# A change to a kernel

A Trainium2 kernel in raw Bass. Each change is traced through the code before it is run; then its result is given, and at the end why.

## The inputs

The reference program's inputs, by name, type and shape:

~~~text
x: float32 [2, 512, 512]
ctx_512: float32 [2, 1024, 128]
g_xattn: float32 [1]
g_ffn: float32 [1]
L0_xattn_Wq: float32 [2048, 512]
L0_xattn_w_kc_q: float32 [16, 128, 384]
L0_xattn_w_kc_kv: float32 [16, 128, 128]
L0_xattn_W_qr: float32 [16, 384, 64]
L0_xattn_W_kr: float32 [16, 128, 64]
L0_xattn_Wo: float32 [512, 2048]
L0_ffn_w1: float32 [2048, 512]
L0_ffn_g1: float32 [512]
L0_ffn_w2: float32 [2048, 512]
L0_ffn_g2: float32 [512]
L0_ffn_w3: float32 [512, 2048]
L0_ffn_g3: float32 [2048]
~~~

## The kernel

This version passes the check below. Parts that the changes do not touch are left out, as marked.

~~~python
from contextlib import ExitStack
import numpy as np
import concourse.bass as bass
from concourse import mybir
ALU = mybir.AluOpType
ACT = mybir.ActivationFunctionType
F32 = mybir.dt.float32
F32R = mybir.dt.float32r
BF16 = mybir.dt.bfloat16
FP8 = mybir.dt.float8e4
I32 = mybir.dt.int32
AX_X = mybir.AxisListType.X
P = 128
BATCH, SEQ, DIM = 2, 512, 512
LCTX, DC = 1024, 128
HEADS, HK, DCQ, R = 16, 128, 384, 64
FF = 2048
TOK = BATCH * SEQ
TT = TOK // P
ST = SEQ // P
LT = LCTX // P
DT = DIM // P
QT = DCQ // P
PAIRS = HEADS // 2
UNITS = 2 * HEADS
NF = 512
WPARTS = 4
WHALF = FF // 2
LN_EPS = 1e-05
RMS_EPS = 1e-08
QMAX = 127.0
MAGIC = 1.5 * 2.0 ** 23
ATANH_HALF = 0.5493061443340549
SCORE_STEP = {0: 0, 1: 1, 3: 2, 4: 3}
EXP_STEP = {s + 1: t for s, t in SCORE_STEP.items()}
INV_STEP = {s + 2: t for s, t in SCORE_STEP.items()}
PV_STEP = [[(1, 6)], [(1, 7)], [], [(0, 0), (0, 1)], [(0, 2)], [(0, 3)], [(0, 4)], [(0, 5)]]
ET_RING = 4
CTX_STEP = 2
WEIGHT_STEPS = {0: (3,), 1: (4,), 3: (0, 3, 6, 7)}
SIDE_STEPS = [(0, 1, 2, 4, 5, 6, 7), (1, 2, 3, 5, 6, 7), (0, 1, 2, 4, 5, 6, 7), (2, 5)]
# ... lines 42 to 53 left out
PROLOGUE_TASKS = [("m",), ("a",), ("k", 0, 0), ("k", 0, 1), ("q", 0), ("k", 1, 0), ("k", 1, 1)]
def orders(first, last):
    seq = [t for w in range(4) for _, t in sorted(side_tasks(w, first, last).items())]
    skip = ST if first else 0
    return {t: i + skip for i, t in enumerate(seq)}
ORDER = {"first": orders(True, False), "mid": orders(False, False), "last": orders(False, True)}
SIDE_PER_PAIR = len(ORDER["mid"])
SIDE_BASE = len(PROLOGUE_TASKS) - ST
HI_KINDS = ("q", "k", "b")
HI_ORDER = {v: {t: i for i, t in enumerate([t for t in o if t[0] in HI_KINDS])} for v, o in ORDER.items()}
HI_PER_PAIR = len(HI_ORDER["mid"])
HI_BASE = sum(t[0] in HI_KINDS for t in PROLOGUE_TASKS)
def side_index(p, variant, task):
    return SIDE_PER_PAIR * p + (SIDE_BASE + ORDER[variant][task])
def hi_index(p, variant, task):
    return HI_PER_PAIR * p + (HI_BASE + HI_ORDER[variant][task])
LN_VAR_DONE = 3
ROPE_DONE = 5
def build(nc, A):
    with ExitStack() as ctx:
        def sb(name, shape, dt=F32):
            return ctx.enter_context(nc.sbuf_tensor(name, shape, dt))
        def pst(name, shape, dt=F32):
            return ctx.enter_context(nc.psum_tensor(name, shape, dt))
        def sem(name):
            return ctx.enter_context(nc.semaphore(name))
# ... lines 80 to 82 left out
        wq8 = sb("wq8", [P, 3 * WPARTS, FF], FP8)
        E = sb("E", [P, 2, ST, LCTX])
# ... lines 85 to 90 left out
        g_tanh = small[:, 59:61]
# ... lines 92 to 100 left out
        def sa(name, shape, dt=F32):
            return att.enter_context(nc.sbuf_tensor(name, shape, dt))
# ... lines 103 to 130 left out
        qn12 = sb("qn12", [P, 2, 2, DIM], BF16)
        q12T = sb("q12T", [P, 2, 2, DT, P], BF16)
        y_f = sb("y_f", [P, 2, DIM])
        yg = sb("yg", [P, 2, 2, DIM])
        junk = sb("junk", [P, FF + DIM])
        sil = sb("sil", [P, 2, NF])
        h_f = sb("h_f", [P, 2, FF])
        hg = sb("hg", [P, 2, FF])
        qn3 = sb("qn3", [P, 2, FF], BF16)
        q3T = sb("q3T", [P, 2, FF // P, P], BF16)
        identb = sb("identb", [P, P], BF16)
        fs = sb("fs", [P, 128])
        f_atanh = fs[:, 0:3]
        f_scr = fs[:, 3:21]
        f_w127 = fs[:, 21:24]
        y_ms = fs[:, 24:26]
        y_rms = fs[:, 26:28]
        y_am = fs[:, 28:32]
        y_fac = fs[:, 32:36]
        y_deq = fs[:, 36:40]
        h_ms = fs[:, 40:42]
        h_rms = fs[:, 42:44]
        h_am4 = fs[:, 44:52]
        h_am = fs[:, 52:54]
        h_fac = fs[:, 54:56]
        h_deq = fs[:, 56:58]
        magic = fs[:, 58:59]
        f_mhalf = fs[:, 59:61]
        ln2_mv = fs[:, 64:80].rearrange("p (t c) -> p t c", c=2)
        ln2_rstd = fs[:, 80:88]
        ln2_eps = fs[:, 88:96]
        g_bc = E[:, 0, :, :].rearrange("p a b -> p (a b)")
        g12 = g_bc[:, 0:2 * DIM].rearrange("p (k d) -> p k d", k=2)
        g3 = g_bc[:, 2 * DIM:2 * DIM + FF]
# ... lines 165 to 167 left out
        ps_side = pst("ps_side", [P, NF])
        ps_s4 = ps_s[:, :, :].rearrange("p a (b c) -> p (a b) c", c=NF)
# ... lines 170 to 175 left out
        ld_qw, ld_kr, ld_bw, ld_g = (sem(n) for n in ("ld_qw", "ld_kr", "ld_bw", "ld_g"))
# ... lines 177 to 182 left out
        side_done, side_hi, side_freed = sem("side_done"), sem("side_hi"), sem("side_freed")
# ... lines 184 to 188 left out
        pool_passed, pe_passed = sem("pool_passed"), sem("pe_passed")
# ... lines 190 to 196 left out
        LAST_SIDE = SIDE_PER_PAIR * 7 + SIDE_BASE + len(ORDER["last"])
        def is0(p):
            return isinstance(p, int) and p == 0
        def next_unit(p, w):
            return (p, w + 1) if w < 3 else (p + 1, 0)
        def keys_index(p, variant, w):
            nw = (w + 1) % 4
            if nw == 1:
                if is0(p):
                    return len(PROLOGUE_TASKS) - 1
                return SIDE_PER_PAIR * p + (SIDE_BASE - SIDE_PER_PAIR + ORDER["mid"][("k", 1, 1)])
            return side_index(p, variant, ("k", 3, 1) if nw == 3 else ("q", nw // 2))
        y_ready, yg_ready, yam_ready, yms_ready, yms_scaled, yrms_ready, yfac_chain, q12_ready = (
            sem(n) for n in ("y_ready", "yg_ready", "yam_ready", "yms_ready", "yms_scaled", "yrms_ready",
                             "yfac_chain", "q12_ready"))
        t12_done, q12T_ready, gate_done, up_done, sil_done, h_done, hg_done, ham_ready = (
            sem(n) for n in ("t12_done", "q12T_ready", "gate_done", "up_done", "sil_done", "h_done", "hg_done",
                             "ham_ready"))
        hms_ready, hms_scaled, hrms_ready, hfac_chain, hround_done, q3_ready, t3_done, q3T_ready = (
            sem(n) for n in ("hms_ready", "hms_scaled", "hrms_ready", "hfac_chain", "hround_done", "q3_ready",
                             "t3_done", "q3T_ready"))
        mm3_done, out_done, stored, ffn_chain, atanh_dve, atanh_act, ln2_var, ln2_done = (
            sem(n) for n in ("mm3_done", "out_done", "stored", "ffn_chain", "atanh_dve", "atanh_act", "ln2_var",
                             "ln2_done"))
        HC = FF // NF
        YCH, HCH = 4, 4
        def ffn_steps(step, loop):
            step(-1, 1, prep=True)
            step(0, 0, mm=True, prep=True)
            step(1, 1, mm=True, prep=True, quant=True)
            step(2, 0, mm=True, prep=True, quant=True, out=True)
            with loop(1, 3) as j:
                for k in (1, 2):
                    step(2 * j + k, k % 2, mm=True, prep=True, quant=True, out=True)
            step(7, 1, mm=True, quant=True, out=True)
            step(8, 0, quant=True, out=True)
            step(9, 1, out=True)
        def x_tile(t):
            return x_sb[:, bass.ds(t, 1), :].rearrange("p o d -> p (o d)")
        def ffn_sp(sp):
            sp.wait_ge(et_done, LT * (UNITS - 1))
            sp.dma_start(g12[:, 0, :], A["g1"].partition_broadcast(P)).then_inc(ld_g, 16)
            sp.dma_start(g12[:, 1, :], A["g2"].partition_broadcast(P)).then_inc(ld_g, 16)
            sp.dma_start(g3, A["g3"].partition_broadcast(P)).then_inc(ld_g, 16)
            with sp.Fori(0, TT) as t:
                sp.wait_ge(out_done, t + 1)
                sp.dma_start(out_dram[:, bass.ds(t, 1), :], x_sb[:, bass.ds(t, 1), :]).then_inc(stored, 16)
            sp.wait_ge(stored, 16 * TT)
        def ffn_pool(pool):
            pool.wait_ge(ln2_var, 1)
            nc.gpsimd.tensor_tensor(ln2_rstd, ln2_eps, minus_half, ALU.pow).then_inc(ln2_done, 1)
            def inv_root(ms, scaled_sem, ready_sem, n, out, t):
                pool.sem_inc(pool_passed, 1)
                nc.gpsimd.tensor_scalar(ms, ms, 1.0 / n, RMS_EPS, ALU.mult, ALU.add).then_inc(scaled_sem, 1)
                pool.wait_ge(scaled_sem, t + 1)
                nc.gpsimd.tensor_tensor(out, ms, minus_half[:, 0:1], ALU.pow).then_inc(ready_sem, 1)
            def step(t, k, mm=False, prep=False, quant=False, out=False):
                for c in range(HC if mm else 1):
                    if mm:
                        cols = slice(c * NF, (c + 1) * NF)
                        if c == 0:
                            pool.wait_ge(ld_g, 48)
                            if not (isinstance(t, int) and t < 2):
                                pool.wait_ge(q3_ready, t - 1)
                        pool.wait_ge(h_done, 4 * t + (c + 1))
                        nc.gpsimd.tensor_tensor(hg[:, k, cols], h_f[:, k, cols], g3[:, cols], ALU.mult).then_inc(hg_done, 1)
                    if prep and c == 0:
                        pool.wait_ge(yms_ready, t + 2)
                        inv_root(y_ms[:, 1 - k:2 - k], yms_scaled, yrms_ready, DIM, y_rms[:, 1 - k:2 - k], t + 1)
                if mm:
                    pool.wait_ge(hms_ready, t + 1)
                    inv_root(h_ms[:, k:k + 1], hms_scaled, hrms_ready, FF, h_rms[:, k:k + 1], t)
            ffn_steps(step, pool.Fori)
        def ffn_pe(pe):
            pe.wait_ge(w_taken, 48)
            t12 = ps_ctx[:, :].bitcast(BF16).rearrange("p (i c s) -> p i c s", i=2, c=DT)
            t3 = ps_et[:, :, :].rearrange("p a b -> p (a b)").bitcast(BF16).rearrange("p (a c s) -> p a c s", a=2, c=8)
            def step(t, k, mm=False, prep=False, quant=False, out=False):
                for c in range(HC if mm else 0):
                    cols = slice(c * NF, (c + 1) * NF)
                    pe.wait_ge(q12T_ready, t + 1)
                    if not (isinstance(t, int) and t == 0 and c < 2):
                        pe.wait_ge(h_done, 4 * t + (c - 1))
                    pe.sem_inc(pe_passed, 1)
                    for i, done in ((0, gate_done), (1, up_done)):
                        for d in range(DT):
                            last = nc.tensor.matmul(ps_s4[:, 2 * i + c % 2, :], q12T[:, k, i, d, :],
                                                    wq8[:, DT * i + d, cols], start=(d == 0), stop=(d == DT - 1))
                        last.then_inc(done, 1)
                if prep:
                    pe.wait_ge(q12_ready, t + 2)
                    if not (isinstance(t, int) and t < 0):
                        pe.wait_ge(q12T_ready, t + 1)
                    for i in range(2):
                        for d in range(DT):
                            last = nc.tensor.transpose(t12[:, i, d, :], qn12[:, 1 - k, i, d * P:(d + 1) * P], identb[:, :])
                    last.then_inc(t12_done, 1)
                if out:
                    pe.wait_ge(q3_ready, t - 1)
                    if not (isinstance(t, int) and t < 3):
                        pe.wait_ge(q3T_ready, 2 * t - 4)
                    for a in range(2):
                        for c in range(8):
                            last = nc.tensor.transpose(t3[:, a, c, :], qn3[:, k, (8 * a + c) * P:(8 * a + c + 1) * P], identb[:, :])
                        last.then_inc(t3_done, 1)
                    pe.wait_ge(q3T_ready, 2 * t - 2)
                    if not (isinstance(t, int) and t < 3):
                        pe.wait_ge(out_done, t - 2)
                    pe.sem_inc(pe_passed, 1)
                    for f in range(FF // P):
                        last = nc.tensor.matmul(ps_side[:, :], q3T[:, k, f, :], wq8[:, 2 * DT + f // 4, (f % 4) * NF:(f % 4 + 1) * NF],
                                                start=(f == 0), stop=(f == FF // P - 1))
                    last.then_inc(mm3_done, 1)
            ffn_steps(step, pe.Fori)
        def ffn_act(act):
            act.wait_ge(atanh_dve, 4)
            nc.scalar.activation(f_scr[:, 3:6], f_scr[:, 0:3], ACT.Ln).then_inc(atanh_act, 1)
            act.wait_ge(atanh_dve, 5)
            nc.scalar.activation(f_scr[:, 6:9], f_atanh, ACT.Tanh).then_inc(atanh_act, 1)
            t12 = ps_ctx[:, :].bitcast(BF16)
            t3 = ps_et[:, :, :].rearrange("p a b -> p (a b)").bitcast(BF16).rearrange("p (a c) -> p a c", a=2)
            def step(t, k, mm=False, prep=False, quant=False, out=False):
                def silu(c):
                    act.wait_ge(gate_done, 4 * t + (c + 1))
                    nc.scalar.activation(sil[:, c % 2, :], ps_s4[:, c % 2, :], ACT.Silu,
                                         scale=y_deq[:, 2 * k:2 * k + 1]).then_inc(sil_done, 1)
                if mm:
                    silu(0)
                if prep:
                    if not (isinstance(t, int) and t < 0):
                        act.wait_ge(yms_ready, t + 1)
                    act.wait_ge(y_ready, t + 2)
                    nc.scalar.activation(junk[:, FF:], y_f[:, 1 - k, :], ACT.Square,
                                         accum_out=y_ms[:, 1 - k:2 - k]).then_inc(yms_ready, 1)
                if mm:
                    silu(1)
                    silu(2)
                if quant:
                    act.wait_ge(hfac_chain, HCH * t)
                    nc.scalar.activation(hg[:, 1 - k, :], hg[:, 1 - k, :], ACT.Identity, bias=magic,
                                         scale=h_fac[:, 1 - k:2 - k]).then_inc(hround_done, 1)
                if mm:
                    silu(3)
                if prep:
                    act.wait_ge(t12_done, t + 2)
                    copy_act(q12T[:, 1 - k, :, :, :].rearrange("p i c s -> p (i c s)"), t12).then_inc(q12T_ready, 1)
                if out:
                    for a in range(2):
                        act.wait_ge(t3_done, 2 * t + (a - 3))
                        copy_act(q3T[:, k, 8 * a:8 * a + 8, :].rearrange("p c s -> p (c s)"), t3[:, a, :]).then_inc(q3T_ready, 1)
                if mm:
                    if not (isinstance(t, int) and t < 1):
                        act.wait_ge(hms_ready, t)
                    act.wait_ge(h_done, 4 * t + 4)
                    nc.scalar.activation(junk[:, 0:FF], h_f[:, k, :], ACT.Square, accum_out=h_ms[:, k:k + 1]).then_inc(hms_ready, 1)
            ffn_steps(step, act.Fori)
        def ffn_dve(dve):
            count = [0]
            def link(ins):
                count[0] += 1
                ins.then_inc(ffn_chain, 1)
                dve.wait_ge(ffn_chain, count[0])
            one_m, arg = f_scr[:, 9:12], f_scr[:, 0:3]
            nc.vector.tensor_copy(identb[:, :], ident[:, :])
# ... lines 361 to 365 left out
            nc.vector.tensor_scalar(f_scr[:, 15:18], w_mean, 1.0, None, ALU.add).then_inc(atanh_dve, 1)
            dve.wait_ge(atanh_dve, 3)
            nc.vector.tensor_tensor(arg, f_scr[:, 15:18], f_scr[:, 12:15], ALU.mult).then_inc(atanh_dve, 1)
            for t in range(TT):
                last = nc.vector.bn_stats(ln_st[:, t, :], x_sb[:, t, :])
# ... lines 371 to 373 left out
            link(last)
            nc.vector.tensor_scalar(ln2_eps, ln2_mv[:, :, 1], LN_EPS, None, ALU.add).then_inc(ln2_var, 1)
            dve.wait_ge(atanh_act, 1)
            nc.vector.tensor_scalar(f_atanh, f_scr[:, 3:6], 0.5, None, ALU.mult).then_inc(atanh_dve, 1)
            link(nc.vector.tensor_tensor(f_scr[:, 15:18], f_scr[:, 15:18], one_m, ALU.mult))
            link(nc.vector.reciprocal(f_scr[:, 12:15], f_scr[:, 15:18]))
            dve.wait_ge(atanh_act, 2)
            link(nc.vector.tensor_tensor(f_scr[:, 6:9], w_mean, f_scr[:, 6:9], ALU.subtract))
            link(nc.vector.tensor_tensor(f_scr[:, 6:9], f_scr[:, 6:9], f_scr[:, 12:15], ALU.mult))
            link(nc.vector.tensor_tensor(f_atanh, f_atanh, f_scr[:, 6:9], ALU.add))
            link(nc.vector.tensor_scalar(f_atanh, f_atanh, 1.0 / QMAX, None, ALU.mult))
            link(nc.vector.tensor_scalar(f_w127, f_atanh, g_tanh[:, 1:2], None, ALU.mult))
            dve.wait_ge(ln2_done, 1)
            dve.wait_ge(ld_g, 48)
            def step(t, k, mm=False, prep=False, quant=False, out=False):
                n = 1 - k
                def product(c):
                    cols = slice(c * NF, (c + 1) * NF)
                    if c == 0 and not (isinstance(t, int) and t < 2):
                        dve.wait_ge(hms_ready, t - 1)
                        dve.wait_ge(hg_done, 4 * t - 4)
                    dve.wait_ge(up_done, 4 * t + (c + 1))
                    dve.wait_ge(sil_done, 4 * t + (c + 1))
                    nc.vector.scalar_tensor_tensor(h_f[:, k, cols], ps_s4[:, 2 + c % 2, :], y_deq[:, 2 * k + 1:2 * k + 2],
                                                   sil[:, c % 2, :], ALU.mult, ALU.mult).then_inc(h_done, 1)
                def chunk_max(c):
                    dve.wait_ge(hg_done, 4 * t + (c + 1))
                    nc.vector.tensor_reduce(h_am4[:, 4 * k + c:4 * k + c + 1], hg[:, k, c * NF:(c + 1) * NF], AX_X,
                                            ALU.max, apply_absolute_value=True).then_inc(ham_ready, 1)
                def prep_norm():
                    if not (isinstance(t, int) and t < 1):
                        dve.wait_ge(yms_ready, t)
                    nc.vector.tensor_scalar(y_f[:, n, :], x_tile(t + 1), fs[:, bass.ds(2 * t + 66, 1)],
                                            fs[:, bass.ds(t + 81, 1)], ALU.subtract, ALU.mult).then_inc(y_ready, 1)
                    dve.wait_ge(y_ready, t + 2)
                    nc.vector.tensor_tensor(yg[:, n, 0, :], y_f[:, n, :], g12[:, 0, :], ALU.mult)
                    nc.vector.tensor_tensor(yg[:, n, 1, :], y_f[:, n, :], g12[:, 1, :], ALU.mult).then_inc(yg_ready, 1)
                    dve.wait_ge(yg_ready, t + 2)
                    nc.vector.tensor_reduce(y_am[:, 2 * n:2 * n + 2], yg[:, n, :, :], AX_X, ALU.max,
                                            apply_absolute_value=True).then_inc(yam_ready, 1)
                def scales(am, rms, fac, deq, weight, chain, at):
                    def chained(i, ins):
                        ins.then_inc(chain, 1)
                        dve.wait_ge(chain, at + (i + 1))
                    chained(0, nc.vector.tensor_scalar(am, am, rms, 1e-4, ALU.mult, ALU.max))
                    chained(1, nc.vector.reciprocal(fac, am))
                    nc.vector.tensor_tensor(deq, am, weight, ALU.mult)
                    chained(2, nc.vector.tensor_scalar(fac, fac, rms, QMAX, ALU.mult, ALU.mult))
                def prep_quant():
                    dve.wait_ge(yrms_ready, t + 2)
                    dve.wait_ge(yam_ready, t + 2)
                    if not (isinstance(t, int) and t < 1):
                        dve.wait_ge(h_done, 4 * t)
                    scales(y_am[:, 2 * n:2 * n + 2], y_rms[:, n:n + 1], y_fac[:, 2 * n:2 * n + 2], y_deq[:, 2 * n:2 * n + 2],
                           f_atanh[:, 0:2], yfac_chain, YCH * t + YCH)
                    for i in range(2):
                        last = nc.vector.tensor_scalar(yg[:, n, i, :], yg[:, n, i, :], y_fac[:, 2 * n + i:2 * n + i + 1], MAGIC,
                                                       ALU.mult, ALU.add)
                    last.then_inc(yfac_chain, 1)
                    dve.wait_ge(yfac_chain, YCH * t + 2 * YCH)
                    nc.vector.tensor_scalar(qn12[:, n, :, :], yg[:, n, :, :], MAGIC, QMAX, ALU.subtract, ALU.min)\
                        .then_inc(q12_ready, 1)
                if mm:
                    product(0)
                if prep:
                    prep_norm()
                if mm:
                    product(1)
                    chunk_max(0)
                if quant:
                    dve.wait_ge(hrms_ready, t)
                    dve.wait_ge(ham_ready, 4 * t)
                    if not (isinstance(t, int) and t < 3):
                        dve.wait_ge(out_done, t - 2)
                    nc.vector.tensor_reduce(h_am[:, n:n + 1], h_am4[:, 4 * n:4 * n + 4], AX_X, ALU.max).then_inc(hfac_chain, 1)
                    dve.wait_ge(hfac_chain, HCH * t - (HCH - 1))
                    scales(h_am[:, n:n + 1], h_rms[:, n:n + 1], h_fac[:, n:n + 1], h_deq[:, n:n + 1], f_w127[:, 2:3],
                           hfac_chain, HCH * t - (HCH - 1))
                if mm:
                    product(2)
                    chunk_max(1)
                if prep:
                    prep_quant()
                if mm:
                    product(3)
                    chunk_max(2)
                if quant:
                    dve.wait_ge(hround_done, t)
                    if not (isinstance(t, int) and t < 3):
                        dve.wait_ge(t3_done, 2 * t - 4)
                    nc.vector.tensor_scalar(qn3[:, n, :], hg[:, n, :], MAGIC, QMAX, ALU.subtract, ALU.min).then_inc(q3_ready, 1)
                if mm:
                    chunk_max(3)
                if out:
                    dve.wait_ge(mm3_done, t - 1)
                    x = x_tile(t - 2)
                    nc.vector.scalar_tensor_tensor(x, ps_side[:, :], h_deq[:, k:k + 1], x, ALU.mult, ALU.add).then_inc(out_done, 1)
            ffn_steps(step, dve.Fori)
        def load_qw(sp, p):
            sp.dma_start(wq_s[:, :, :], A["wq"][bass.ds(p, 1)].rearrange("o h k d -> k (o h) d")).then_inc(ld_qw, 16)
            sp.dma_start(wkcq_s[:, :, :, :], A["wkcqT"][bass.ds(p, 1)].rearrange("o q h t k -> q (o h) t k")).then_inc(ld_qw, 16)
            sp.dma_start(wqr_s[:, :, :, :], A["wqr"][bass.ds(p, 1)].rearrange("o q h t r -> q (o h) t r")).then_inc(ld_qw, 16)
        def load_kr(sp, p):
            sp.dma_start(wkr_s[:, :, :], A["wkr"][bass.ds(p, 1)].rearrange("o h d r -> d (o h) r")).then_inc(ld_kr, 16)
        def sp_pair(sp, p, variant, part):
            if variant != "last":
                sp.wait_ge(side_done, 2 if is0(p) else SIDE_PER_PAIR * p + (SIDE_BASE - SIDE_PER_PAIR + ORDER["mid"][("a",)] + 1))
                load_qw(sp, p + 1)
                sp.wait_ge(wk_ready, 2 * p + 2)
# ... lines 483 to 508 left out
        def pool_unit(pool, p, w):
            for t in range(ST):
                e = E[:, w % 2, t, :]
                k = (w % 2) * ST + t
                pool.wait_ge(inv_done, 16 * p + (4 * w + t + 1))
                pool.sem_inc(pool_passed, 1)
                nc.gpsimd.tensor_scalar(e, e, rowinv[:, k:k + 1], 1.0, ALU.mult, ALU.mult).then_inc(scaled, 1)
        def pool_pair(pool, p, last=False):
            for w in range(4 - last):
                pool_unit(pool, *next_unit(p, w))
# ... lines 519 to 534 left out
        def side_matmuls(pe, p, variant, task, at=None):
# ... lines 536 to 674 left out
        def copy_act(out, in_):
            return nc.scalar.activation(out, in_, ACT.Copy)
        def side_high(act, p, variant, task, at=None):
# ... lines 678 to 690 left out
        def wk_high(act, h, ready):
            act.wait_ge(ld_kr, ready)
            copy_act(wk_hi[:, h, :, :], wkr_s[:, h, :].rearrange("p (o r) -> p o r", o=1).broadcast_to([P, 2, R]))\
                .then_inc(wkhi_ready, 1)
        def exp_tile(act, p, w, t):
            act.wait_ge(max_done, 16 * p + (4 * w + t + 1))
            k = (w % 2) * ST + t
            nc.scalar.activation(E[:, w % 2, t, :], ps_s[:, t % 2, :], ACT.Exp, bias=negmax[:, k:k + 1],
                                 accum_out=rowsum[:, k:k + 1]).then_inc(exp_done, 1)
        def ctx_high(act, p, w):
            act.wait_ge(pv_done, 32 * p + (8 * w + 8))
            copy_act(ctx_hi[:, w % 2, :], ps_ctx[:, :]).then_inc(ctxhi_done, 1)
        def sum_half(act, p, g, part):
            j, half = divmod(g, 2)
            if not (is0(p) and g == 0):
                act.wait_ge(w_taken, 6 * p + g)
            act.wait_ge(ld_w[half], 48 * p + 16 * (j + 1))
            at = part * 2 + (8 * j + half)
            nc.scalar.activation(w_neg[:, :], w_stage[:, half, :], ACT.Abs, accum_out=w_sum[:, bass.ds(at, 1)])\
                .then_inc(w_taken, 1)
# ... lines 711 to 763 left out
        def lo_part(out, full, hi):
            return nc.vector.tensor_tensor(out, full, hi.bitcast(F32), ALU.subtract)
        def side_low(dve, p, variant, task, at=None, hi_at=None):
# ... lines 767 to 790 left out
        def wk_low(dve, h, ready):
            dve.wait_ge(wkhi_ready, ready)
            nc.vector.tensor_tensor(wk_lo[:, h, :, :], wkr_s[:, h, :].rearrange("p (o r) -> p o r", o=1).broadcast_to([P, 2, R]),
                                    wk_hi[:, h, :, :].bitcast(F32), ALU.subtract).then_inc(wk_ready, 1)
        def max_tile(dve, p, w, t):
            dve.wait_ge(scores_done, 16 * p + (4 * w + t + 1))
            k = (w % 2) * ST + t
            nc.vector.tensor_reduce(negmax[:, k:k + 1], ps_s[:, t % 2, :], AX_X, ALU.max, negate=True).then_inc(max_done, 1)
        def inv_tile(dve, p, w, t):
            dve.wait_ge(exp_done, 16 * p + (4 * w + t + 1))
            k = (w % 2) * ST + t
            nc.vector.reciprocal(rowinv[:, k:k + 1], rowsum[:, k:k + 1]).then_inc(inv_done, 1)
        def ctx_low(dve, p, w):
            dve.wait_ge(ctxhi_done, 4 * p + (w + 1))
            lo_part(ctx_lo[:, w % 2, :], ps_ctx[:, :], ctx_hi[:, w % 2, :]).then_inc(ctx_done, 1)
        wq8_words = wq8[:, :, :].rearrange("p a b -> p (a b)").bitcast(I32)
        def quant_start(dve, p, g):
            j, half = divmod(g, 2)
            dve.wait_ge(w_taken, 6 * p + g)
            dve.wait_ge(ld_w[half], 48 * p + 16 * (j + 1))
            nc.vector.tensor_scalar(w_neg[:, :], w_stage[:, half, :], w_nthr[:, j:j + 1], None, ALU.is_lt)\
                .then_inc(w_neg_ready, 1)
        def quant_end(dve, p, g, part):
            j, half = divmod(g, 2)
            nc.vector.scalar_tensor_tensor(w_tern[:, :], w_stage[:, half, :], w_thr[:, j:j + 1], w_neg[:, :],
                                           ALU.is_gt, ALU.subtract, saturate=False).then_inc(w_tern_ready, 1)
            dve.wait_ge(w_tern_ready, 6 * p + (g - 24 + 1))
            at = part * (FF // 4) + (j * WPARTS * FF // 4 + half * WHALF // 4)
            nc.vector.tensor_copy(wq8_words[:, bass.ds(at, WHALF // 4)], w_tern[:, :].bitcast(I32)).then_inc(w_taken, 1)
# ... lines 820 to 847 left out
        def _(dve):
            count = [0]
            def link(ins):
                count[0] += 1
                ins.then_inc(dve_pro, 1)
                dve.wait_ge(dve_pro, count[0])
# ... lines 854 to 904 left out
            dve.wait_ge(thr_chain, 1)
            nc.vector.tensor_scalar(w_mean, w_mean, 1.0 / (DIM * FF), None, ALU.mult).then_inc(thr_chain, 1)
            dve.wait_ge(thr_chain, 2)
            nc.vector.tensor_scalar(w_thr, w_mean, RMS_EPS, ATANH_HALF, ALU.add, ALU.mult)
            nc.vector.tensor_scalar(w_nthr, w_mean, RMS_EPS, -ATANH_HALF, ALU.add, ALU.mult).then_inc(thr_chain, 1)
            dve.wait_ge(thr_chain, 3)
            with dve.Fori(4, 7) as p:
# ... lines 912 to 914 left out
            for s in range(ST):
                dve.wait_ge(side_done, LAST_SIDE + s + 1)
                x = x_sb[:, ST + s, :]
                nc.vector.scalar_tensor_tensor(x, ps_side[:, :], g_tanh[:, 0:1], x, ALU.mult, ALU.add).then_inc(side_freed, 1)
            ffn_dve(dve)
def trig_tables():
    inv_freq = (np.float32(1.0) / np.float32(10000.0) ** (np.arange(0, DC, 2, dtype=np.float32) / np.float32(DC))).astype(np.float32)
    freqs = np.arange(LCTX, dtype=np.float32)[:, None] * inv_freq[None, :]
    cos = np.repeat(np.cos(freqs), 2, axis=-1)
    sin = np.repeat(np.sin(freqs), 2, axis=-1)
    sin[:, :DC // 2] *= -1
    return np.stack([cos, sin]).astype(np.float32)
def kernel(**inputs):
# ... lines 928 to 949 left out
    aps = {k[3:]: nc.dram_tensor(k, v.shape, mybir.dt.from_np(v.dtype), kind="ExternalInput").ap() for k, v in arrays.items()}
    aps["out"] = nc.dram_tensor("out", (TOK, DIM), F32, kind="ExternalOutput").ap()
# ... lines 952 to 955 left out
~~~

## The check

Each version is built for the chip and then run in the instruction-level simulator with its race detector on. The run must end, and the outputs must be finite and agree with the reference within bounds. A version can fail by a data race, a semaphore race, a deadlock, NaN or inf, wrong values, a read of memory that it has not written, or a refusal by the build. The simulator fills memory that was never written with NaN and refuses most reads of bytes that still belong to an earlier tile.

## Change 1, to the kernel above

~~~diff
--- before.py
+++ after.py
@@ -158,7 +158,8 @@
         f_mhalf = fs[:, 59:61]
         ln2_mv = fs[:, 64:80].rearrange("p (t c) -> p t c", c=2)
         ln2_rstd = fs[:, 80:88]
-        ln2_eps = fs[:, 88:96]
+        ln2_nbias = fs[:, 88:96]
+        ln2_eps = fs[:, 96:104]
         g_bc = E[:, 0, :, :].rearrange("p a b -> p (a b)")
         g12 = g_bc[:, 0:2 * DIM].rearrange("p (k d) -> p k d", k=2)
         g3 = g_bc[:, 2 * DIM:2 * DIM + FF]
@@ -206,28 +207,32 @@
                     return len(PROLOGUE_TASKS) - 1
                 return SIDE_PER_PAIR * p + (SIDE_BASE - SIDE_PER_PAIR + ORDER["mid"][("k", 1, 1)])
             return side_index(p, variant, ("k", 3, 1) if nw == 3 else ("q", nw // 2))
-        y_ready, yg_ready, yam_ready, yms_ready, yms_scaled, yrms_ready, yfac_chain, q12_ready = (
+        y_ready, yg_ready, yam_ready, yms_ready, yms_scaled, yrms_ready, yfac_chain, q12_ready, ydeq_ready = (
             sem(n) for n in ("y_ready", "yg_ready", "yam_ready", "yms_ready", "yms_scaled", "yrms_ready",
-                             "yfac_chain", "q12_ready"))
+                             "yfac_chain", "q12_ready", "ydeq_ready"))
         t12_done, q12T_ready, gate_done, up_done, sil_done, h_done, hg_done, ham_ready = (
             sem(n) for n in ("t12_done", "q12T_ready", "gate_done", "up_done", "sil_done", "h_done", "hg_done",
                              "ham_ready"))
-        hms_ready, hms_scaled, hrms_ready, hfac_chain, hround_done, q3_ready, t3_done, q3T_ready = (
+        hms_ready, hms_scaled, hrms_ready, hfac_chain, hround_done, q3_ready, t3_done, et_free = (
             sem(n) for n in ("hms_ready", "hms_scaled", "hrms_ready", "hfac_chain", "hround_done", "q3_ready",
-                             "t3_done", "q3T_ready"))
-        mm3_done, out_done, stored, ffn_chain, atanh_dve, atanh_act, ln2_var, ln2_done = (
-            sem(n) for n in ("mm3_done", "out_done", "stored", "ffn_chain", "atanh_dve", "atanh_act", "ln2_var",
-                             "ln2_done"))
+                             "t3_done", "et_free"))
+        hdeq_ready = sem("hdeq_ready")
+        mm3_done, side_read, stored, ffn_chain, atanh_dve, atanh_act, ln2_var, ln2_done, ln2_bias = (
+            sem(n) for n in ("mm3_done", "side_read", "stored", "ffn_chain", "atanh_dve", "atanh_act", "ln2_var",
+                             "ln2_done", "ln2_bias"))
         HC = FF // NF
-        YCH, HCH = 4, 4
+        HCH = 4
+        TURN_AT, T3_AT = 0, (1, 2)
+        SIDE_READ0, ET_FREE0 = 1, 2
         def ffn_steps(step, loop):
-            step(-1, 1, prep=True)
-            step(0, 0, mm=True, prep=True)
-            step(1, 1, mm=True, prep=True, quant=True)
-            step(2, 0, mm=True, prep=True, quant=True, out=True)
+            step(-2, 0, norm=True)
+            step(-1, 1, norm=True, turn=True)
+            step(0, 0, mm=True, norm=True, turn=True)
+            step(1, 1, mm=True, norm=True, turn=True, quant=True)
             with loop(1, 3) as j:
-                for k in (1, 2):
-                    step(2 * j + k, k % 2, mm=True, prep=True, quant=True, out=True)
+                for k in (0, 1):
+                    step(2 * j + k, k, mm=True, norm=True, turn=True, quant=True, out=True)
+            step(6, 0, mm=True, turn=True, quant=True, out=True)
             step(7, 1, mm=True, quant=True, out=True)
             step(8, 0, quant=True, out=True)
             step(9, 1, out=True)
@@ -239,30 +244,34 @@
             sp.dma_start(g12[:, 1, :], A["g2"].partition_broadcast(P)).then_inc(ld_g, 16)
             sp.dma_start(g3, A["g3"].partition_broadcast(P)).then_inc(ld_g, 16)
             with sp.Fori(0, TT) as t:
-                sp.wait_ge(out_done, t + 1)
+                sp.wait_ge(side_read, t + (SIDE_READ0 + 1))
                 sp.dma_start(out_dram[:, bass.ds(t, 1), :], x_sb[:, bass.ds(t, 1), :]).then_inc(stored, 16)
             sp.wait_ge(stored, 16 * TT)
         def ffn_pool(pool):
             pool.wait_ge(ln2_var, 1)
             nc.gpsimd.tensor_tensor(ln2_rstd, ln2_eps, minus_half, ALU.pow).then_inc(ln2_done, 1)
+            pool.wait_ge(ld_g, 48)
             def inv_root(ms, scaled_sem, ready_sem, n, out, t):
                 pool.sem_inc(pool_passed, 1)
                 nc.gpsimd.tensor_scalar(ms, ms, 1.0 / n, RMS_EPS, ALU.mult, ALU.add).then_inc(scaled_sem, 1)
                 pool.wait_ge(scaled_sem, t + 1)
                 nc.gpsimd.tensor_tensor(out, ms, minus_half[:, 0:1], ALU.pow).then_inc(ready_sem, 1)
-            def step(t, k, mm=False, prep=False, quant=False, out=False):
+            def step(t, k, mm=False, norm=False, turn=False, quant=False, out=False):
                 for c in range(HC if mm else 1):
                     if mm:
                         cols = slice(c * NF, (c + 1) * NF)
-                        if c == 0:
-                            pool.wait_ge(ld_g, 48)
-                            if not (isinstance(t, int) and t < 2):
-                                pool.wait_ge(q3_ready, t - 1)
+                        if c == 0 and not (isinstance(t, int) and t < 2):
+                            pool.wait_ge(q3_ready, t - 1)
                         pool.wait_ge(h_done, 4 * t + (c + 1))
                         nc.gpsimd.tensor_tensor(hg[:, k, cols], h_f[:, k, cols], g3[:, cols], ALU.mult).then_inc(hg_done, 1)
-                    if prep and c == 0:
-                        pool.wait_ge(yms_ready, t + 2)
-                        inv_root(y_ms[:, 1 - k:2 - k], yms_scaled, yrms_ready, DIM, y_rms[:, 1 - k:2 - k], t + 1)
+                    if norm and c == 0:
+                        if not (isinstance(t, int) and t < 0):
+                            pool.wait_ge(q12_ready, t + 1)
+                        pool.wait_ge(y_ready, t + 3)
+                        for i in range(2):
+                            nc.gpsimd.tensor_tensor(yg[:, k, i, :], y_f[:, k, :], g12[:, i, :], ALU.mult).then_inc(yg_ready, 1)
+                        pool.wait_ge(yms_ready, t + 3)
+                        inv_root(y_ms[:, k:k + 1], yms_scaled, yrms_ready, DIM, y_rms[:, k:k + 1], t + 2)
                 if mm:
                     pool.wait_ge(hms_ready, t + 1)
                     inv_root(h_ms[:, k:k + 1], hms_scaled, hrms_ready, FF, h_rms[:, k:k + 1], t)
@@ -271,37 +280,38 @@
             pe.wait_ge(w_taken, 48)
             t12 = ps_ctx[:, :].bitcast(BF16).rearrange("p (i c s) -> p i c s", i=2, c=DT)
             t3 = ps_et[:, :, :].rearrange("p a b -> p (a b)").bitcast(BF16).rearrange("p (a c s) -> p a c s", a=2, c=8)
-            def step(t, k, mm=False, prep=False, quant=False, out=False):
-                for c in range(HC if mm else 0):
-                    cols = slice(c * NF, (c + 1) * NF)
-                    pe.wait_ge(q12T_ready, t + 1)
-                    if not (isinstance(t, int) and t == 0 and c < 2):
-                        pe.wait_ge(h_done, 4 * t + (c - 1))
-                    pe.sem_inc(pe_passed, 1)
-                    for i, done in ((0, gate_done), (1, up_done)):
-                        for d in range(DT):
-                            last = nc.tensor.matmul(ps_s4[:, 2 * i + c % 2, :], q12T[:, k, i, d, :],
-                                                    wq8[:, DT * i + d, cols], start=(d == 0), stop=(d == DT - 1))
-                        last.then_inc(done, 1)
-                if prep:
-                    pe.wait_ge(q12_ready, t + 2)
-                    if not (isinstance(t, int) and t < 0):
+            def step(t, k, mm=False, norm=False, turn=False, quant=False, out=False):
+                for c in range(HC):
+                    if mm:
+                        cols = slice(c * NF, (c + 1) * NF)
                         pe.wait_ge(q12T_ready, t + 1)
-                    for i in range(2):
-                        for d in range(DT):
-                            last = nc.tensor.transpose(t12[:, i, d, :], qn12[:, 1 - k, i, d * P:(d + 1) * P], identb[:, :])
-                    last.then_inc(t12_done, 1)
+                        if not (isinstance(t, int) and t == 0 and c < 2):
+                            pe.wait_ge(h_done, 4 * t + (c - 1))
+                        pe.sem_inc(pe_passed, 1)
+                        for i, done in ((0, gate_done), (1, up_done)):
+                            for d in range(DT):
+                                last = nc.tensor.matmul(ps_s4[:, 2 * i + c % 2, :], q12T[:, k, i, d, :],
+                                                        wq8[:, DT * i + d, cols], start=(d == 0), stop=(d == DT - 1))
+                            last.then_inc(done, 1)
+                    if turn and c == TURN_AT:
+                        pe.wait_ge(q12_ready, t + 2)
+                        if not (isinstance(t, int) and t < 0):
+                            pe.wait_ge(q12T_ready, t + 1)
+                        for i in range(2):
+                            for d in range(DT):
+                                last = nc.tensor.transpose(t12[:, i, d, :], qn12[:, 1 - k, i, d * P:(d + 1) * P], identb[:, :])
+                        last.then_inc(t12_done, 1)
+                    if out and c in T3_AT:
+                        a = T3_AT.index(c)
+                        if a == 0:
+                            pe.wait_ge(q3_ready, t - 1)
+                        pe.wait_ge(et_free, 2 * t + (a - 3 + ET_FREE0))
+                        for b in range(8):
+                            last = nc.tensor.transpose(t3[:, a, b, :], qn3[:, k, (8 * a + b) * P:(8 * a + b + 1) * P], identb[:, :])
+                        last.then_inc(t3_done, 1)
                 if out:
-                    pe.wait_ge(q3_ready, t - 1)
-                    if not (isinstance(t, int) and t < 3):
-                        pe.wait_ge(q3T_ready, 2 * t - 4)
-                    for a in range(2):
-                        for c in range(8):
-                            last = nc.tensor.transpose(t3[:, a, c, :], qn3[:, k, (8 * a + c) * P:(8 * a + c + 1) * P], identb[:, :])
-                        last.then_inc(t3_done, 1)
-                    pe.wait_ge(q3T_ready, 2 * t - 2)
-                    if not (isinstance(t, int) and t < 3):
-                        pe.wait_ge(out_done, t - 2)
+                    pe.wait_ge(et_free, 2 * t + (ET_FREE0 - 2))
+                    pe.wait_ge(side_read, t + (SIDE_READ0 - 2))
                     pe.sem_inc(pe_passed, 1)
                     for f in range(FF // P):
                         last = nc.tensor.matmul(ps_side[:, :], q3T[:, k, f, :], wq8[:, 2 * DT + f // 4, (f % 4) * NF:(f % 4 + 1) * NF],
@@ -313,37 +323,37 @@
             nc.scalar.activation(f_scr[:, 3:6], f_scr[:, 0:3], ACT.Ln).then_inc(atanh_act, 1)
             act.wait_ge(atanh_dve, 5)
             nc.scalar.activation(f_scr[:, 6:9], f_atanh, ACT.Tanh).then_inc(atanh_act, 1)
+            act.wait_ge(ln2_bias, 1)
             t12 = ps_ctx[:, :].bitcast(BF16)
             t3 = ps_et[:, :, :].rearrange("p a b -> p (a b)").bitcast(BF16).rearrange("p (a c) -> p a c", a=2)
-            def step(t, k, mm=False, prep=False, quant=False, out=False):
-                def silu(c):
-                    act.wait_ge(gate_done, 4 * t + (c + 1))
-                    nc.scalar.activation(sil[:, c % 2, :], ps_s4[:, c % 2, :], ACT.Silu,
-                                         scale=y_deq[:, 2 * k:2 * k + 1]).then_inc(sil_done, 1)
-                if mm:
-                    silu(0)
-                if prep:
+            def step(t, k, mm=False, norm=False, turn=False, quant=False, out=False):
+                if norm:
                     if not (isinstance(t, int) and t < 0):
-                        act.wait_ge(yms_ready, t + 1)
-                    act.wait_ge(y_ready, t + 2)
-                    nc.scalar.activation(junk[:, FF:], y_f[:, 1 - k, :], ACT.Square,
-                                         accum_out=y_ms[:, 1 - k:2 - k]).then_inc(yms_ready, 1)
-                if mm:
-                    silu(1)
-                    silu(2)
+                        act.wait_ge(yg_ready, 2 * t + 2)
+                    nc.scalar.activation(y_f[:, k, :], x_tile(t + 2), ACT.Identity, bias=fs[:, bass.ds(t + 90, 1)],
+                                         scale=fs[:, bass.ds(t + 82, 1)]).then_inc(y_ready, 1)
+                for c in range(HC):
+                    if mm:
+                        act.wait_ge(gate_done, 4 * t + (c + 1))
+                        nc.scalar.activation(sil[:, c % 2, :], ps_s4[:, c % 2, :], ACT.Silu,
+                                             scale=y_deq[:, 2 * k:2 * k + 1]).then_inc(sil_done, 1)
+                    if norm and c == 0:
+                        if not (isinstance(t, int) and t < -1):
+                            act.wait_ge(yms_ready, t + 2)
+                        act.wait_ge(y_ready, t + 3)
+                        nc.scalar.activation(junk[:, FF:], y_f[:, k, :], ACT.Square,
+                                             accum_out=y_ms[:, k:k + 1]).then_inc(yms_ready, 1)
+                    if turn and c == TURN_AT:
+                        act.wait_ge(t12_done, t + 2)
+                        copy_act(q12T[:, 1 - k, :, :, :].rearrange("p i c s -> p (i c s)"), t12).then_inc(q12T_ready, 1)
+                    if out and c in T3_AT:
+                        a = T3_AT.index(c)
+                        act.wait_ge(t3_done, 2 * t + (a - 3))
+                        copy_act(q3T[:, k, 8 * a:8 * a + 8, :].rearrange("p c s -> p (c s)"), t3[:, a, :]).then_inc(et_free, 1)
                 if quant:
                     act.wait_ge(hfac_chain, HCH * t)
                     nc.scalar.activation(hg[:, 1 - k, :], hg[:, 1 - k, :], ACT.Identity, bias=magic,
                                          scale=h_fac[:, 1 - k:2 - k]).then_inc(hround_done, 1)
-                if mm:
-                    silu(3)
-                if prep:
-                    act.wait_ge(t12_done, t + 2)
-                    copy_act(q12T[:, 1 - k, :, :, :].rearrange("p i c s -> p (i c s)"), t12).then_inc(q12T_ready, 1)
-                if out:
-                    for a in range(2):
-                        act.wait_ge(t3_done, 2 * t + (a - 3))
-                        copy_act(q3T[:, k, 8 * a:8 * a + 8, :].rearrange("p c s -> p (c s)"), t3[:, a, :]).then_inc(q3T_ready, 1)
                 if mm:
                     if not (isinstance(t, int) and t < 1):
                         act.wait_ge(hms_ready, t)
@@ -377,15 +387,15 @@
             nc.vector.tensor_scalar(f_atanh, f_scr[:, 3:6], 0.5, None, ALU.mult).then_inc(atanh_dve, 1)
             link(nc.vector.tensor_tensor(f_scr[:, 15:18], f_scr[:, 15:18], one_m, ALU.mult))
             link(nc.vector.reciprocal(f_scr[:, 12:15], f_scr[:, 15:18]))
+            dve.wait_ge(ln2_done, 1)
+            nc.vector.scalar_tensor_tensor(ln2_nbias, ln2_mv[:, :, 0], -1.0, ln2_rstd, ALU.mult, ALU.mult).then_inc(ln2_bias, 1)
             dve.wait_ge(atanh_act, 2)
             link(nc.vector.tensor_tensor(f_scr[:, 6:9], w_mean, f_scr[:, 6:9], ALU.subtract))
             link(nc.vector.tensor_tensor(f_scr[:, 6:9], f_scr[:, 6:9], f_scr[:, 12:15], ALU.mult))
             link(nc.vector.tensor_tensor(f_atanh, f_atanh, f_scr[:, 6:9], ALU.add))
             link(nc.vector.tensor_scalar(f_atanh, f_atanh, 1.0 / QMAX, None, ALU.mult))
             link(nc.vector.tensor_scalar(f_w127, f_atanh, g_tanh[:, 1:2], None, ALU.mult))
-            dve.wait_ge(ln2_done, 1)
-            dve.wait_ge(ld_g, 48)
-            def step(t, k, mm=False, prep=False, quant=False, out=False):
+            def step(t, k, mm=False, norm=False, turn=False, quant=False, out=False):
                 n = 1 - k
                 def product(c):
                     cols = slice(c * NF, (c + 1) * NF)
@@ -400,74 +410,74 @@
                     dve.wait_ge(hg_done, 4 * t + (c + 1))
                     nc.vector.tensor_reduce(h_am4[:, 4 * k + c:4 * k + c + 1], hg[:, k, c * NF:(c + 1) * NF], AX_X,
                                             ALU.max, apply_absolute_value=True).then_inc(ham_ready, 1)
-                def prep_norm():
-                    if not (isinstance(t, int) and t < 1):
-                        dve.wait_ge(yms_ready, t)
-                    nc.vector.tensor_scalar(y_f[:, n, :], x_tile(t + 1), fs[:, bass.ds(2 * t + 66, 1)],
-                                            fs[:, bass.ds(t + 81, 1)], ALU.subtract, ALU.mult).then_inc(y_ready, 1)
-                    dve.wait_ge(y_ready, t + 2)
-                    nc.vector.tensor_tensor(yg[:, n, 0, :], y_f[:, n, :], g12[:, 0, :], ALU.mult)
-                    nc.vector.tensor_tensor(yg[:, n, 1, :], y_f[:, n, :], g12[:, 1, :], ALU.mult).then_inc(yg_ready, 1)
-                    dve.wait_ge(yg_ready, t + 2)
-                    nc.vector.tensor_reduce(y_am[:, 2 * n:2 * n + 2], yg[:, n, :, :], AX_X, ALU.max,
-                                            apply_absolute_value=True).then_inc(yam_ready, 1)
-                def scales(am, rms, fac, deq, weight, chain, at):
+                def scales(am, rms, fac, chain, at):
                     def chained(i, ins):
                         ins.then_inc(chain, 1)
                         dve.wait_ge(chain, at + (i + 1))
                     chained(0, nc.vector.tensor_scalar(am, am, rms, 1e-4, ALU.mult, ALU.max))
                     chained(1, nc.vector.reciprocal(fac, am))
-                    nc.vector.tensor_tensor(deq, am, weight, ALU.mult)
-                    chained(2, nc.vector.tensor_scalar(fac, fac, rms, QMAX, ALU.mult, ALU.mult))
-                def prep_quant():
-                    dve.wait_ge(yrms_ready, t + 2)
-                    dve.wait_ge(yam_ready, t + 2)
-                    if not (isinstance(t, int) and t < 1):
-                        dve.wait_ge(h_done, 4 * t)
-                    scales(y_am[:, 2 * n:2 * n + 2], y_rms[:, n:n + 1], y_fac[:, 2 * n:2 * n + 2], y_deq[:, 2 * n:2 * n + 2],
-                           f_atanh[:, 0:2], yfac_chain, YCH * t + YCH)
+                    ins = nc.vector.tensor_scalar(fac, fac, rms, QMAX, ALU.mult, ALU.mult)
+                    chained(2, ins)
+                def norm_max():
+                    dve.wait_ge(yg_ready, 2 * t + 6)
+                    nc.vector.tensor_reduce(y_am[:, 2 * k:2 * k + 2], yg[:, k, :, :], AX_X, ALU.max,
+                                            apply_absolute_value=True).then_inc(yam_ready, 1)
+                def norm_quant():
+                    dve.wait_ge(yrms_ready, t + 3)
+                    dve.wait_ge(yam_ready, t + 3)
+                    scales(y_am[:, 2 * k:2 * k + 2], y_rms[:, k:k + 1], y_fac[:, 2 * k:2 * k + 2], yfac_chain, 4 * t + 8)
                     for i in range(2):
-                        last = nc.vector.tensor_scalar(yg[:, n, i, :], yg[:, n, i, :], y_fac[:, 2 * n + i:2 * n + i + 1], MAGIC,
+                        last = nc.vector.tensor_scalar(yg[:, k, i, :], yg[:, k, i, :], y_fac[:, 2 * k + i:2 * k + i + 1], MAGIC,
                                                        ALU.mult, ALU.add)
                     last.then_inc(yfac_chain, 1)
-                    dve.wait_ge(yfac_chain, YCH * t + 2 * YCH)
-                    nc.vector.tensor_scalar(qn12[:, n, :, :], yg[:, n, :, :], MAGIC, QMAX, ALU.subtract, ALU.min)\
+                    dve.wait_ge(yfac_chain, 4 * t + 12)
+                    if not (isinstance(t, int) and t < 0):
+                        dve.wait_ge(t12_done, t + 1)
+                    nc.vector.tensor_scalar(qn12[:, k, :, :], yg[:, k, :, :], MAGIC, QMAX, ALU.subtract, ALU.min)\
                         .then_inc(q12_ready, 1)
+                def norm_deq():
+                    if mm:
+                        dve.wait_ge(h_done, 4 * t + 4)
+                    nc.vector.tensor_tensor(y_deq[:, 2 * k:2 * k + 2], y_am[:, 2 * k:2 * k + 2], f_atanh[:, 0:2], ALU.mult)\
+                        .then_inc(ydeq_ready, 1)
                 if mm:
+                    if not (isinstance(t, int) and t < 0):
+                        dve.wait_ge(ydeq_ready, t + 1)
                     product(0)
-                if prep:
-                    prep_norm()
+                if norm:
+                    norm_max()
                 if mm:
                     product(1)
                     chunk_max(0)
                 if quant:
                     dve.wait_ge(hrms_ready, t)
                     dve.wait_ge(ham_ready, 4 * t)
-                    if not (isinstance(t, int) and t < 3):
-                        dve.wait_ge(out_done, t - 2)
                     nc.vector.tensor_reduce(h_am[:, n:n + 1], h_am4[:, 4 * n:4 * n + 4], AX_X, ALU.max).then_inc(hfac_chain, 1)
                     dve.wait_ge(hfac_chain, HCH * t - (HCH - 1))
-                    scales(h_am[:, n:n + 1], h_rms[:, n:n + 1], h_fac[:, n:n + 1], h_deq[:, n:n + 1], f_w127[:, 2:3],
-                           hfac_chain, HCH * t - (HCH - 1))
+                    scales(h_am[:, n:n + 1], h_rms[:, n:n + 1], h_fac[:, n:n + 1], hfac_chain, HCH * t - (HCH - 1))
+                    if not (isinstance(t, int) and t < 2):
+                        dve.wait_ge(side_read, t + (SIDE_READ0 - 2))
+                    nc.vector.tensor_tensor(h_deq[:, n:n + 1], h_am[:, n:n + 1], f_w127[:, 2:3], ALU.mult).then_inc(hdeq_ready, 1)
                 if mm:
                     product(2)
                     chunk_max(1)
-                if prep:
-                    prep_quant()
+                if norm:
+                    norm_quant()
                 if mm:
                     product(3)
                     chunk_max(2)
+                if norm:
+                    norm_deq()
                 if quant:
                     dve.wait_ge(hround_done, t)
-                    if not (isinstance(t, int) and t < 3):
-                        dve.wait_ge(t3_done, 2 * t - 4)
                     nc.vector.tensor_scalar(qn3[:, n, :], hg[:, n, :], MAGIC, QMAX, ALU.subtract, ALU.min).then_inc(q3_ready, 1)
                 if mm:
                     chunk_max(3)
                 if out:
                     dve.wait_ge(mm3_done, t - 1)
+                    dve.wait_ge(hdeq_ready, t - 1)
                     x = x_tile(t - 2)
-                    nc.vector.scalar_tensor_tensor(x, ps_side[:, :], h_deq[:, k:k + 1], x, ALU.mult, ALU.add).then_inc(out_done, 1)
+                    nc.vector.scalar_tensor_tensor(x, ps_side[:, :], h_deq[:, k:k + 1], x, ALU.mult, ALU.add).then_inc(side_read, 1)
             ffn_steps(step, dve.Fori)
         def load_qw(sp, p):
             sp.dma_start(wq_s[:, :, :], A["wq"][bass.ds(p, 1)].rearrange("o h k d -> k (o h) d")).then_inc(ld_qw, 16)
@@ -915,7 +925,9 @@
             for s in range(ST):
                 dve.wait_ge(side_done, LAST_SIDE + s + 1)
                 x = x_sb[:, ST + s, :]
-                nc.vector.scalar_tensor_tensor(x, ps_side[:, :], g_tanh[:, 0:1], x, ALU.mult, ALU.add).then_inc(side_freed, 1)
+                nc.vector.scalar_tensor_tensor(x, ps_side[:, :], g_tanh[:, 0:1], x, ALU.mult, ALU.add)\
+                    .then_inc(side_freed if s < ST - 1 else side_read, 1)
+            dve.sem_inc(et_free, ET_FREE0)
             ffn_dve(dve)
 def trig_tables():
     inv_freq = (np.float32(1.0) / np.float32(10000.0) ** (np.arange(0, DC, 2, dtype=np.float32) / np.float32(DC))).astype(np.float32)
~~~

### Trace

1. The diff, in order.
- `fs`: `ln2_nbias` takes columns 88:96 and `ln2_eps` moves to 96:104.
- Semaphores: `ydeq_ready`, `hdeq_ready`, `et_free`, `side_read` and `ln2_bias` are added. `q3T_ready` and `out_done` go.
- Constants: `TURN_AT=0`, `T3_AT=(1,2)`, `SIDE_READ0=1`, `ET_FREE0=2`.
- `ffn_steps`: normalisation runs two tiles ahead, and the loop covers t=2..5.
- SP waits on `side_read`.
- Pool: takes over the `yg` products and waits `ld_g` once.
- PE: the turn moves after chunk 0, and the two t3 halves go after chunks 1 and 2 with waits on `et_free`.
- ACT: takes over `y_f`, and its copies move between the silus.
- DVE: writes `ln2_nbias`, `y_deq` and `h_deq` separately. The waits on `t3_done`, `ld_g` and `out_done` go.
- Tail: the last side step increments `side_read`, then `dve.sem_inc(et_free, ET_FREE0)`.

2. `fs` is 128 wide, so 96:104 fits. For t=-2 the scale column is t+82=80 and the bias column is t+90=88. For t=5 they are 87 and 95. Both stay inside `ln2_rstd` and `ln2_nbias`. ACT waits `ln2_bias` 1, and the DVE write follows `ln2_done` 1. `(-mean)*rstd` as bias with scale rstd gives (x-mean)*rstd, so the arithmetic holds.

3. Can ACT overwrite `y_f[:, k]` early? At t=0 it waits `yg_ready` 2, which is both products of tile 0. The Square of tile 0 is covered by `yms_ready` ≥ 1, waited at t=-1. At t=2 the wait is 6, which is tiles 0 to 2. Closed by `act.wait_ge(yg_ready, 2 * t + 2)`.

4. Pool writes `yg[:, k]` at t=0 after `q12_ready` 1, so tile 0 has been consumed by DVE. The values `y_ready` t+3 and `yms_ready` t+3 are 1 at t=-2 and match. `inv_root` receives t+2=0 and waits for 1, which is right. DVE waits `yg_ready` 2t+6, which is 2 at t=-2. `yfac_chain` starts at 4t+8=0 and reaches 4 at 4t+12. All agree. The ACT Square of tile t+2 rewrites `y_ms[k]`. Tile t's root is covered by the `t12_done` wait of step t-1, through `q12_ready` and `yrms_ready`.

5. Is qn3 safe without its `t3_done` wait? At step t DVE writes qn3[n] for tile t-1, and the previous occupant, tile t-3, is transposed at step t-1. DVE's own out part of step t-1 waits `mm3_done` t-2. PE issues that matmul group after the transposes and after the wait on both copies. At t=3 that is `mm3_done` 1. Closed. The qn12 write at t=0 waits `t12_done` 1, tile 0. Closed too.

6. `side_read` starts at 1 from the last side step. DVE's h_deq write waits t-1, which is 1 at t=2 and 2 at t=3, after tile 0's output. PE's down projection waits 1 at t=2. SP waits t+2, which is 2 for tile 0. The values agree. `hdeq_ready` is t-1 at output, which is 1 at t=2, incremented at t=1.

7. `y_deq`: who orders ACT's read? DVE writes tile 0's pair in `norm_deq`, after `.then_inc(q12_ready, 1)`, and signals `ydeq_ready`. Only DVE waits on `ydeq_ready`. The silu at t=0 waits `gate_done` 1, which follows `q12T_ready` 1, `t12_done` 1 and `q12_ready` 1. All of these trace to DVE before the `y_deq` write. Pool's signals to ACT up to there rest on nothing later from DVE either. So no printed wait orders tile 0's `y_deq` write before that silu. The write is three elements' worth of work behind the q12 write at most, while the reader sits behind eight transposes, a copy and eight matmuls, so stale data is unlikely in time. It remains an unordered pair.

8. Correction to step 7: the size there is simply one two-element-wide instruction per partition. The ordering finding is unchanged.

9. `et_free` is a new name. Its printed increments are 2 from `dve.sem_inc(et_free, ET_FREE0)` and one per ACT copy, `copy_act(q3T...).then_inc(et_free, 1)`. The first step with `out=True` is t=2, from j=1, k=0.
- PE at t=2, c=1, a=0: `pe.wait_ge(et_free, 2 * t + (a - 3 + ET_FREE0))` is 4+(0-3+2)=3.
- `et_free` at that moment is 2, since no ACT copy to q3T has run.
- The first such copy, at t=2, c=1, waits `t3_done` 2·2+(0-3)=1.
- `t3_done` is raised only by the PE transposes that stand behind the wait for 3.

10. Could another increment supply the third count? DVE's `sem_inc` occurs once, before `ffn_dve`. Steps -2 to 1 have no `out`, so ACT adds nothing. The name did not exist before the change, and the diff adds no other increment of it, so left-out unchanged lines cannot raise it. The down-projection wait `2 * t + (ET_FREE0 - 2)` is 4 at t=2, which is base 2 plus both copies. This confirms the count base, so the transpose wait asks for the very copy that it feeds. PE never passes it.

11. The rest of the system then stops. ACT waits for `t3_done` 1, DVE's output waits `mm3_done` 1, and SP waits `side_read` 2. Nothing ends.

12. Could steps -2 to 1 block before that? PE at t=0 chunk 2 waits `h_done` 1. DVE's product(0) needs up, sil and `ydeq_ready` 1, all available. PE's turn at t=0 waits `q12_ready` 2, signalled at step -1. ACT's copy of tile 1 comes after silu(0). At t=1 DVE waits `hround_done` 1 and ACT `hfac_chain` 4, signalled at t=1 by the reduction and `scales`. No cycle, so execution reaches t=2.

13. Weighing: the circular wait in step 9 is certain on every schedule, since 3 is asked and only 2 can exist. The unordered `y_deq` read of step 7 comes earlier in program order, and a strict detector may report it first, but in time the write lies far ahead of the read. The forecast is a deadlock at t=2 on PE, with the data race as the alternative.

Verdict before the run: it deadlocks (chance of passing: 3 in 100).

### Result

The version failed with a data race.

~~~text
RaceCondition: Single-core race (core 0)
READ(fs) without proper synchronization with prior op WRITE(fs) which is DVE instruction #915, but this READ is only synchronized with DVE instructions through #914.
Prior Instruction I-6449 : DVE TensorTensor out=[dt.float32@fs_set+36:[[128, 128], [1, 2]]] in=[dt.float32@fs_set+28:[[128, 128], [1, 2]], dt.float32@fs_set:[[128, 128], [1, 2]]] op=AluOpType.mult  update:S[ydeq_ready]++1
Current Instruction I-4840 : ACT Activation wait:S[gate_done]>=1 out=[dt.float32@sil_set:[[1024, 128], [1, 512]]] in=[dt.float32@ps_s_set:[[2048, 128], [1, 512]], 0, dt.float32@fs_set+36:[[128, 128], [1, 1]], 0] func=ActivationFunctionType.Silu  update:S[sil_done]++1
~~~

## Trying a fix

Step 7 found the race: ACT's silu, I-4840, waits only `gate_done` 1, while DVE #915, I-6449, writes `y_deq` at `fs` column 36; synchronization stops at #914. ACT needs `ydeq_ready` t+1. Step 9's separate deadlock needs `et_free` lowered by two.

~~~diff
--- before.py
+++ after.py
@@ -306,5 +306,5 @@
                         if a == 0:
                             pe.wait_ge(q3_ready, t - 1)
-                        pe.wait_ge(et_free, 2 * t + (a - 3 + ET_FREE0))
+                        pe.wait_ge(et_free, 2 * t + (a - 5 + ET_FREE0))
                         for b in range(8):
                             last = nc.tensor.transpose(t3[:, a, b, :], qn3[:, k, (8 * a + b) * P:(8 * a + b + 1) * P], identb[:, :])
@@ -335,4 +335,6 @@
                 for c in range(HC):
                     if mm:
+                        if c == 0:
+                            act.wait_ge(ydeq_ready, t + 1)
                         act.wait_ge(gate_done, 4 * t + (c + 1))
                         nc.scalar.activation(sil[:, c % 2, :], ps_s4[:, c % 2, :], ACT.Silu,
~~~

`ydeq_ready` reaches t+1 in DVE step t-2, so ACT's new wait closes no cycle and covers every tile. PE's transposes then ask 1 and 2 at t=2, met by the initial 2; at t=3 they ask 3 and 4, the two copies of t=2. The down projection still asks 2t. The remaining risk is a further fault in the moved waits that the race hid; recounting the printed ones shows none. Chance of passing: 87 in 100.

The patched version passed the check.

The pass confirms that both hunks together satisfy the check; the patched version was not run on a chip. The patch cures the race and gives up no part of the change. At t=0 the new ACT wait supplies the missing edge; later `h_done` waits already cover the other tiles. A PE wait on `ydeq_ready` before chunk 0 would also serve. No run tested the `et_free` hunk alone, so it is not proven singly.

## Why change 1 failed

The rule comes from the message: a semaphore covers its writer only up to the instruction that raised it. Before the change, `nc.vector.tensor_tensor(deq, am, weight, ALU.mult)` stood inside `scales`, ahead of the `q12_ready` write, so that chain covered it.

The Trainium skill's architecture page calls unsynced concurrent access to the same memory a real hazard. Nothing in the program orders the pair on a chip either (not run).

The trace in hindsight. Step 13 went wrong. It admitted "a strict detector may report it first", then dismissed the race because "in time the write lies far ahead of the read". The check runs a race detector, and the silu stands at t=0, while the blocked wait stands at t=2. Step 12 itself showed that execution gets past t=0, so program order ranked the race first. Certainty over schedules did not help the deadlock, since the missing edge is equally certain.

Step 7 also miscounts. `gate_done` follows four matmuls (`DT` is 4), not eight. Its "three elements' worth" was corrected in step 8.

Step 11 names the wrong place for DVE. PE stops after chunk 1 of t=2, when `up_done` is 10, so DVE stops in `product(2)` at `up_done` 11 and never reaches its output's wait on `mm3_done`.

The deadlock of steps 9 and 10 follows from the printed code, but the failing run stopped before reaching it, so it was never seen in a run. The patched version does not have it.

To carry over. When a write is moved behind the instruction whose semaphore its reader's wait chain ends in, check that the reader's waits, directly or through another engine, reach an increment raised by that write or by a later compute instruction or drain of the writing engine. Rank an unordered pair in an early step ahead of a blocked wait in a later one, whatever the time between write and read.
